# A change to a kernel

A Trainium2 kernel in Tile. Each change is traced through the code before it is run; then its result is given, and at the end why.

## The inputs

From the reference program:

~~~python
kernel_name = 'mk_recurrent_d1_jaxref_r8_1856e0'
~~~

The reference program's inputs, by name, type and shape:

~~~text
L0_attn_x: float32 [2, 1024, 512]
L0_attn_w_qkv: float32 [1536, 512]
L0_attn_b_qkv: float32 [1536]
L0_attn_w_out: float32 [512, 512]
L0_attn_b_out: float32 [512]
L0_ffn_w_gate: float32 [8, 170, 64]
L0_ffn_w_up: float32 [8, 170, 64]
L0_ffn_w_down: float32 [8, 64, 170]
~~~

## The kernel

This version passes the check below. Parts that the changes do not touch are left out, as marked.

~~~python
from contextlib import ExitStack
import numpy as np
import concourse.bass as bass
import concourse.tile as tile
from concourse import mybir
from concourse.masks import make_identity
from concourse._compat import with_exitstack
F32 = mybir.dt.float32
F32R = mybir.dt.float32r
AF = mybir.ActivationFunctionType
ALU = mybir.AluOpType
AX = mybir.AxisListType
PSUM = bass.MemoryType.PSUM
DRAM = bass.MemoryType.DRAM
P = 128
B, S, D = 2, 1024, 512
NT = B * S
H, HD = 32, 16
NG = H // 4
KD = D // P
C8, H8 = D // 8, 170
HID = 8 * H8
NM = (HID + P - 1) // P
EPS = 1e-5
BIG = 1e30
LOW = 2.0**100
ROW_M, ROW_A = 16, 17
NR = 128
_TRIPLES = [(1, 2, 3), (1, 4, 5), (1, 7, 6), (2, 4, 6), (2, 5, 7), (3, 4, 7), (3, 6, 5)]
# ... lines 30 to 45 left out
TERMS = octonion_terms()
class InOrder:
    def __init__(self, tc, engine, held):
        self._tc, self._engine, self._held = tc, engine, held
    def __getattr__(self, name):
        issue = getattr(self._engine, name)
        def held(*args, **kwargs):
            ins = issue(*args, **kwargs)
            return self._tc.keep_in_program_order(ins) if self._held else ins
        return held
# ... lines 56 to 74 left out
):
    nc = tc.nc
    held = [True]
    act_, dve_, pool_, sp_ = (
        InOrder(tc, engine, held) for engine in (nc.scalar, nc.vector, nc.gpsimd, nc.sync)
    )
    def pe(ins):
        return tc.keep_in_program_order(ins)
    NP = NG // 2
    VC = HD + 1
    TT = NT // P
    const = ctx.enter_context(tc.tile_pool(name="const", bufs=1))
    dram = ctx.enter_context(tc.tile_pool(name="dram", bufs=1, space=DRAM))
    spill = ctx.enter_context(tc.tile_pool(name="spill", bufs=2, space=DRAM))
    aw = ctx.enter_context(tc.tile_pool(name="aw", bufs=1))
    wqp = ctx.enter_context(tc.tile_pool(name="wqp", bufs=1))
    stg = ctx.enter_context(tc.tile_pool(name="stg", bufs=2))
    vp = ctx.enter_context(tc.tile_pool(name="vp", bufs=2))
    pp = ctx.enter_context(tc.tile_pool(name="pp", bufs=3))
    op = ctx.enter_context(tc.tile_pool(name="op", bufs=2))
    wk = ctx.enter_context(tc.tile_pool(name="wk", bufs=2))
    ps_e = ctx.enter_context(tc.tile_pool(name="ps_e", bufs=2, space=PSUM))
    ps_x = ctx.enter_context(tc.tile_pool(name="ps_x", bufs=1, space=PSUM))
    ps_o = ctx.enter_context(tc.tile_pool(name="ps_o", bufs=1, space=PSUM))
    ps_m = ctx.enter_context(tc.tile_pool(name="ps_m", bufs=2, space=PSUM))
    ident = const.tile([P, P], F32, name="ident")
    make_identity(nc, ident)
    eps = const.tile([P, 1], F32, name="eps")
    dve_.memset(eps, EPS)
    ones = const.tile([64, P], F32, name="ones")
    dve_.memset(ones, 1.0)
    xnT = const.tile([P, KD, NT], F32, name="xnT")
    att = dram.tile([TT, P, D], F32, name="att")
    proj = dram.tile([TT, P, D], F32, name="proj")
    al_dram = dram.tile([2, H, S], F32, name="al_dram")
    signs_dram = dram.tile([2, 64, HID], F32, name="signs_dram")
    mw = dram.tile([NM, P, 4, P], F32, name="mw")
    wq_raw, wq_tiles = {}, {}
    def load_wq(gp, eng):
        t = wqp.tile([P, 2, KD, 2, 4, 32], F32, tag="wqr", name=f"wqr_{gp[0]}_{gp[1]}")
        for n in range(2):
            eng.dma_start(
                out=t[:, n].rearrange("p k w h e -> p (k w h e)"), in_=wqk[2 * gp[1] + n]
            )
        wq_raw[gp] = t
    def compact_wq(gp):
        t = wq_raw.pop(gp)
        w = wqp.tile([P, KD, 2, P], F32, tag="wq", name=f"wq_{gp[0]}_{gp[1]}")
        for n in range(2):
            for k in range(KD):
                pool_.tensor_copy(
                    w[:, k, :, n * 64 : (n + 1) * 64].rearrange("p w (h d) -> p w h d", d=HD),
                    t[:, n, k, :, :, 0:HD],
                )
        wq_tiles[gp] = w
    q_ring, k_ring = [], []
    def add_ring(pool, qs, ks):
        for n in range(qs):
            q = pool.tile([P, 4, 512], F32R, name=f"q_stack{len(q_ring)}")
            pool_.memset(q[64:128].bitcast(F32), 0.0)
            pool_.memset(q[64:66].bitcast(F32), 1.0)
            q_ring.append(q)
        for n in range(ks):
            k = pool.tile([P, 4, 512], F32R, name=f"k_stack{len(k_ring)}")
            eng = pool_ if k_ring else dve_
            eng.memset(k[64:128].bitcast(F32), -1.0)
            k_ring.append(k)
    wv_tiles = {}
    def load_wv(n):
        w = wqp.tile([P, KD, D // 2], F32, tag="wv", name=f"wv_{n}")
        sp_.dma_start(
            out=w,
            in_=wv.rearrange("(k p) n -> p k n", p=P)[:, :, n % 2 * 256 : n % 2 * 256 + 256],
        )
        wv_tiles[n] = w
    bqk_sb = aw.tile([P, 2 * NG + 1], F32, name="bqk_sb")
    bv_sb = aw.tile([P, D], F32, name="bv_sb")
    mask = aw.tile([P, 512], F32, name="mask")
    bo_sb = aw.tile([P, D], F32, name="bo_sb")
    scale = {n: aw.tile([P, 3], F32, name=f"sc_{n}") for n in "gud"}
    early = ctx.enter_context(tc.tile_pool(name="early", bufs=1))
    wop = ctx.enter_context(tc.tile_pool(name="wop", bufs=1))
    wo_sb = []
    x_tiles = {}
    def load_x(t, eng):
        tag = ("ot", "ot", "oT", "oT", "y", "y", "posb", "scr")[t if t < 8 else 2 + t % 4]
        xt = wk.tile([P, D], F32, tag=tag, name=f"xt_{t}", bufs=1 if t in (6, 7) else 2)
        eng.dma_start(out=xt, in_=x[t * P : (t + 1) * P, :])
        x_tiles[t] = xt
    al = pp.tile([P, 2, S], F32, tag="p", name="al")[0:H]
    act_.dma_start(out=al[:, 0], in_=calibi)
    warm = wk.tile([64, 1], F32, tag="rs1", name="warm")
    act_.activation(warm, ones[:, 0:1], AF.Sqrt)
    for t in range(4):
        load_x(t, sp_)
    load_wq((0, 0), sp_)
    for t in range(4, 8):
        load_x(t, sp_)
    for n in range(2):
        pool_.dma_start(
            out=bqk_sb[n * 64 : n * 64 + 64, 1 - n : 1 - n + 2 * NG],
            in_=bqk.rearrange("(i d) c -> i d c", d=32)[:, 0:HD, :],
        )
    add_ring(early, 1, 1)
    xn_tiles = {}
    moments = {}
    def measure(t, n):
        if t % n == 0:
            moments[t // n * n] = wk.tile([P, n, 2], F32, tag=f"mv{n}", name=f"mv_{t}")
        mv = moments[t // n * n]
        st = wk.tile([P, 6], F32, tag="lst", name=f"lst_{t}")
        dve_.bn_stats(st, x_tiles[t])
        dve_.bn_aggr(mv[:, t % n, :], st)
    def deviation(t, n):
        mv = moments[t]
        sd = wk.tile([P, n], F32, tag=f"sd{n}", name=f"sd_{t}")
        act_.activation(sd, mv[:, :, 1], AF.Sqrt, bias=eps)
        moments[t] = mv, sd
    def factors(t, n):
        mv, sd = moments[t]
        rs = wk.tile([P, n], F32, tag=f"rs{n}", name=f"rs_{t}")
        dve_.reciprocal(rs, sd)
        nb = wk.tile([P, n], F32, tag=f"nb{n}", name=f"nb_{t}")
        dve_.scalar_tensor_tensor(nb, mv[:, :, 0], -1.0, rs, ALU.mult, ALU.mult)
        moments[t] = rs, nb
# ... lines 200 to 212 left out
    mask_r = aw.tile([P, 1, P], F32R, name="mask_r")
    ident_r = aw.tile([P, P], F32R, name="ident_r")
    def make_mask():
        pool_.tensor_copy(ident_r, ident)
        pool_.memset(mask_r.bitcast(F32), 0.0)
        pool_.affine_select(
            out=mask_r,
            in_=mask_r.bitcast(F32),
            pattern=[[0, 1], [1, P]],
            compare_op=ALU.is_ge,
            fill=-LOW,
            base=0,
            channel_multiplier=-1,
        )
    assert all(j == i ^ k for (i, k), (j, _) in TERMS.items())
    sgn = {n: const.tile([P, 4, 8], F32, name=f"sgn_{n}") for n in "id"}
    def make_signs():
        for n, term in (("i", lambda r, c: TERMS[r, c][1]), ("d", lambda r, c: TERMS[c, r][1])):
            pool_.memset(sgn[n], 1.0)
            for row in range(8):
                for col in range(8):
                    if term(row, col) < 0:
                        lo = (row % 2) * 64
                        pool_.memset(sgn[n][lo : lo + 64, row // 2, col : col + 1], -1.0)
    w_tiles = {}
    def load_weight(src, name, eng):
        home, tag = (pp, "p") if name == "g" else (vp, "v")
        w = home.tile([P, 8, H8], F32, tag=tag, name=f"w_{name}")
        eng.dma_start(out=w[0:64].rearrange("p j o -> p (j o)"), in_=src)
        pairs = src.rearrange("p (j s o) -> p j s o", s=2, o=H8)
        swapped = w[64:128].rearrange("p (j s) o -> p j s o", s=2)
        for n in range(2):
            eng.dma_start(out=swapped[:, :, n, :], in_=pairs[:, :, 1 - n, :])
        w_tiles[name] = w
    def ternary_sum(name):
        w = w_tiles[name][0:64].rearrange("p j o -> p (j o)")
        part = wk.tile([64, 1], F32, tag="wsum", name=f"wsum_{name}")
        dve_.tensor_reduce(part, w, AX.X, ALU.add, apply_absolute_value=True)
        w_tiles[name, "sum"] = part
    def ternary_total(name):
        tot = ps_m.tile([P, 512], F32, tag="m", name=f"tot_{name}")
        part = w_tiles.pop((name, "sum"))
        pe(nc.tensor.matmul(tot[:, 0:1], lhsT=ones, rhs=part, start=True, stop=True))
        sc = scale[name]
        n = 1.0 / (64 * HID)
        dve_.tensor_scalar_mul(sc[:, 0:1], tot[:, 0:1], n)
        dve_.tensor_scalar_mul(sc[:, 1:2], sc[:, 0:1], 0.5)
        dve_.tensor_scalar_mul(sc[:, 2:3], sc[:, 0:1], -0.5)
    def ternary_signs(name):
        w = w_tiles[name].rearrange("p j o -> p (j o)")
        sc = scale[name]
        q = wop.tile([P, HID], F32, tag="wo", name=f"q_{name}")
        dve_.tensor_scalar(q, w, sc[:, 2:3], None, ALU.is_lt)
        dve_.scalar_tensor_tensor(w, w, sc[:, 1:2], q, ALU.is_gt, ALU.subtract)
    def keep_signs(n, name):
        sp_.dma_start(
            out=signs_dram[n], in_=w_tiles[name][0:64].rearrange("p j o -> p (j o)")
        )
    nat = {}
    def expand_down(kp, half):
        if half == 0:
            nat[kp] = wop.tile([P, 8, H8], F32, tag="wo", name=f"m_d_{kp}")
        for k in range(4 * half, 4 * half + 4):
            act_.activation(
                nat[kp][:, k, :],
                w_tiles["d"][:, k ^ kp * 2, :],
                AF.Identity,
                scale=sgn["d"][:, kp, k : k + 1],
            )
    def turn_down(kp, first):
        m = nat[kp].rearrange("p k o -> p (k o)")
        last = min(first + 4, NM)
        pt = ps_m.tile([P, 4, P], F32, tag="m", name=f"ptd_{kp}_{first}")
        for mt in range(first, last):
            fs = min(P, HID - mt * P)
            pe(nc.tensor.transpose(pt[:fs, mt - first, :], m[:, mt * P : mt * P + fs], ident))
        md = wk.tile([P, 4, P], F32R, tag="ot", name=f"md_{kp}_{first}")
        full = min(last, HID // P) - first
        act_.copy(md[:, 0:full, :], pt[:, 0:full, :])
        pool_.dma_start(
            out=mw[first : first + full, :, kp, :].rearrange("m p n -> p m n"),
            in_=md[:, 0:full, :].bitcast(F32),
        )
        if last == NM:
            fs = HID - (NM - 1) * P
            act_.copy(md[:fs, full, :], pt[:fs, full, :])
            pool_.dma_start(out=mw[NM - 1, 0:fs, kp, :], in_=md[:fs, full, :].bitcast(F32))
    def alibi_parts():
        for n in range(2):
            if n == 0:
                part = wop.tile([P, S], F32R, tag="wo", name="al_high")[0:H, :]
                dve_.tensor_copy(part, al[:, 0])
                high = part
            else:
                part = al[:, 1].bitcast(F32R)
                dve_.tensor_tensor(part, al[:, 0], high.bitcast(F32), ALU.subtract)
            sp_.dma_start(out=al_dram[n], in_=part.bitcast(F32))
    def norm_item(t):
        home, tag = (ps_x, f"x{t % 3}") if t < 8 else (ps_m, "m")
        pt = home.tile([P, KD, P], F32, tag=tag, name=f"ptx_{t}")
        xn = xn_tiles.pop(t)
        for c in range(KD):
            pe(nc.tensor.transpose(pt[:, c, :], xn[:, c * P : (c + 1) * P], ident))
        act_.copy(xnT[:, :, t * P : (t + 1) * P], pt)
    def q_of(b, g, half):
        return q_ring[(2 * (b * NG + g) + half) % 4]
    def k_of(b, g, half):
        return k_ring[(2 * (b * NG + g) + half) % 5]
    v_tiles, parts = {}, {}
    def begin_v(b, hh):
        v_tiles[b, hh] = vp.tile([P, 8, 16 * VC + 16], F32, tag="v", name=f"v_{b}_{hh}")
        pool_.memset(v_tiles[b, hh], 1.0)
    def v_items(b, hh):
        box = {}
        def product(kt, c):
            if (b, hh) not in v_tiles:
                begin_v(b, hh)
            if c == 0:
                box[kt] = ps_m.tile([P, 512], F32, tag="m", name=f"pv_{b}_{hh}_{kt}")
            ps = box[kt]
            pe(
                nc.tensor.matmul(
                    ps[:, 0:256],
                    lhsT=xnT[:, c, b * S + kt * P : b * S + (kt + 1) * P],
                    rhs=wv_tiles[2 * b + hh][:, c, :],
                    start=(c == 0),
                    stop=(c == KD - 1),
                )
            )
            if (kt, c) == (7, KD - 1) and 2 * b + hh < 2 * B - 1:
                load_wv(2 * b + hh + 1)
            if c == KD - 1:
                dve_.tensor_tensor(
                    v_tiles[b, hh][:, kt, 0 : 16 * VC].rearrange("p (h e) -> p h e", e=VC)[
                        :, :, 0:HD
                    ],
                    ps[:, 0:256].rearrange("p (h d) -> p h d", d=HD),
                    bv_sb[:, hh * 256 : (hh + 1) * 256].rearrange("p (h d) -> p h d", d=HD),
                    ALU.add,
                )
        return [
            (431, lambda kt=kt, c=c: product(kt, c), "v" if c == KD - 1 else None)
            for kt in range(8)
            for c in range(KD)
        ]
    def qk_items(b, gp):
        box = {}
        def product(which, c, kt):
            if (which, c, kt) == (0, 0, 0):
                if (b, gp) not in wq_tiles:
                    compact_wq((b, gp))
                parts[b, gp] = [
                    spill.tile([2, P, S], F32, tag=f"sp{w}", name=f"sp_{b}_{gp}_{w}")
                    for w in range(2)
                ]
            if kt == 0:
                box["ps"] = ps_m.tile([P, 512], F32, tag="m", name=f"pqk_{b}_{gp}_{which}_{c}")
            ps = box["ps"]
            pe(
                nc.tensor.matmul(
                    ps,
                    lhsT=wq_tiles[b, gp][:, kt, which, :],
                    rhs=xnT[:, kt, b * S + c * 512 : b * S + (c + 1) * 512],
                    start=(kt == 0),
                    stop=(kt == KD - 1),
                )
            )
            n = b * NP + gp + 1
            if (which, c, kt) == (1, 1, KD - 1) and n < B * NP:
                load_wq((n // NP, n % NP), sp_)
            if kt < KD - 1:
                return
            bias = bqk_sb[:, 1 + 2 * (which * NP + gp) :][:, 0:1]
            st = stg.tile([P, 2, 512], F32R, tag="st", name=f"st_{b}_{gp}_{which}_{c}")
            act_.activation(st[:, 0, :], ps, AF.Identity, bias=bias)
            dve_.scalar_tensor_tensor(
                st[:, 1, :], ps, bias, st[:, 0, :].bitcast(F32), ALU.add, ALU.subtract
            )
            sp_.dma_start(
                out=parts[b, gp][which][:, :, c * 512 : (c + 1) * 512].rearrange(
                    "l p n -> p l n"
                ),
                in_=st.bitcast(F32),
            )
        return [
            (858, lambda w=w, c=c, kt=kt: product(w, c, kt), "qk" if kt == KD - 1 else None)
            for w in range(2)
            for c in range(2)
            for kt in range(KD)
        ]
    def heads(t, l, g, first, n):
        lo = (g % 2) * 64
        return t[l, lo : lo + 64, first : first + n].rearrange("(h d) n -> d h n", d=HD)
    def fill_k(b, g, half):
        k = k_of(b, g, half)
        for r in range(4):
            sp_.dma_start(
                out=k[r * HD : (r + 1) * HD].bitcast(F32),
                in_=heads(parts[b, g // 2][1], r % 2, g, half * 512, 512),
            )
        sp_.dma_start(
            out=k[64:66].bitcast(F32),
            in_=al_dram[:, 4 * g : 4 * g + 4, half * 512 : half * 512 + 512],
        )
    def fill_q(b, g, half):
        q = q_of(b, g, half)
        for r in range(4):
            sp_.dma_start(
                out=q[r * HD : (r + 1) * HD].bitcast(F32),
                in_=heads(parts[b, g // 2][0], r // 2, g, half * 512, 512),
            )
    x_banks = [0]
    def max_items(b, g, qc):
        tiles = {}
        def begin():
            for name in ("left", "mx")[1 - qc :]:
                tiles[name] = wk.tile([P, 4, 4], F32, tag=name, name=f"{name}_{b}_{g}_{qc}")
        def products(tl, first, count, c, n):
            x_banks[0] += 1
            ps = ps_x.tile(
                [P, 512], F32, tag=f"x{x_banks[0] % 3}", name=f"s1_{b}_{g}_{4 * qc + tl}_{c}_{first}"
            )
            for j in range(count):
                pe(
                    nc.tensor.matmul(
                        ps[:, j * n : (j + 1) * n],
                        lhsT=q_of(b, g, qc)[0 : NR - 2, first + j, tl * P : (tl + 1) * P],
                        rhs=k_of(b, g, c)[0 : NR - 2, first + j, :n],
                        start=True,
                        stop=True,
                    )
                )
            return ps[:, 0 : count * n].rearrange("p (h n) -> p h n", n=n)
        def left(tl, i):
            if (tl, i) == (0, 0):
                begin()
            ps = products(tl, i, 1, 0, 512)
            dve_.tensor_reduce(tiles["left"][:, tl, i : i + 1], ps, AX.X, ALU.max)
        def diagonal(tl, first, count):
            if (qc, tl, first) == (0, 0, 0):
                begin()
            n = (tl + 1) * P
            ps = products(tl, first, count, qc, n)
            block = ps[:, :, tl * P : n]
            dve_.tensor_tensor(
                block,
                block,
                mask[:, 384:512].rearrange("p (h n) -> p h n", h=1).to_broadcast([P, count, P]),
                ALU.add,
            )
            dve_.tensor_reduce(
                tiles["mx"][:, tl, first : first + count], ps, AX.X, ALU.max
            )
        items = []
        for tl in range(4):
            if qc:
                for i in range(4):
                    items.append((1, 512, False, lambda tl=tl, i=i: left(tl, i)))
            count = (4, 2, 1, 1)[tl]
            for i in range(0, 4, count):
                items.append(
                    (
                        count,
                        (tl + 1) * P,
                        True,
                        lambda tl=tl, i=i, count=count: diagonal(tl, i, count),
                    )
                )
        return items, tiles
    def split_max(b, g, qc, tiles):
        mx = tiles["mx"]
        if qc:
            dve_.tensor_tensor(mx, mx, tiles["left"], ALU.max)
        rm = wk.tile([P, 4, 2, 4], F32, tag="rm", name=f"rm_{b}_{g}_{qc}")
        tiles["rm"] = rm
        dve_.tensor_copy(rm[:, :, 0, :].bitcast(F32R), mx)
        dve_.tensor_tensor(rm[:, :, 1, :], mx, rm[:, :, 0, :], ALU.subtract)
    def place_max(b, g, qc, tiles):
        q = q_of(b, g, qc)
        ps = ps_m.tile([P, 512], F32, tag="m", name=f"pm_{b}_{g}_{qc}")
        for tl in range(4):
            pe(
                nc.tensor.transpose(
                    ps[0:8, tl * P : (tl + 1) * P],
                    tiles["rm"][:, tl].rearrange("p l h -> p (l h)"),
                    ident,
                )
            )
        mr = wk.tile([8, 512], F32R, tag="mr", name=f"mr_{b}_{g}_{qc}", bufs=1)
        act_.copy(mr, ps[0:8, :])
        for n in range(2):
            pool_.dma_start(
                out=q[NR - 2 + n : NR - 1 + n].bitcast(F32),
                in_=mr[4 * n : 4 * n + 4, :].bitcast(F32),
            )
    p_tiles, po_tiles = {}, {}
    def cells_of(qc):
        d = 4 * qc
        return [((kt, 0, 512),) for kt in range(d)] + [
            ((d, 0, 512),),
            ((d + 1, 0, 384), (d + 3, 384, 128)),
            ((d + 2, 0, 256),),
        ]
    def banks_of(qc):
        found = []
        for n, cell in enumerate(cells_of(qc)):
            if cell[0][2] == 256:
                for i in (0, 2):
                    found.append((n, i, [(cell[0][0], i + j, 256 * j, 256) for j in range(2)]))
            else:
                for i in range(4):
                    found.append((n, i, [(kt, i, c0, w) for kt, c0, w in cell]))
        return found
    def exp_step(b, g, qc, n, i, pieces):
        q = q_of(b, g, qc)
        if i == 0:
            p_tiles[b, g, qc, n] = pp.tile(
                [P, 4, 512], F32, tag="p", name=f"p_{b}_{g}_{qc}_{n}"
            )
        ps = ps_e.tile([P, 512], F32, tag="e", name=f"s2_{b}_{g}_{qc}_{n}_{i}")
        for kt, h, c0, w in pieces:
            pe(
                nc.tensor.matmul(
                    ps[:, c0 : c0 + w],
                    lhsT=k_of(b, g, kt // 4)[0:NR, h, kt % 4 * P : (kt % 4 + 1) * P],
                    rhs=q[0:NR, h, 512 - w : 512],
                    start=(c0 == 0),
                    stop=(kt < 4 * qc),
# ... lines 541 to 545 left out
    def mask_step(ps, pieces):
        if len(pieces) == 1:
            out, rhs = ps[:, 0:P], mask_r[:, 0, :]
        else:
            step = pieces[1][2]
            out = ps.rearrange("p (c n) -> p c n", n=P)[:, 0 :: step // P, :]
            rhs = mask_r.to_broadcast([P, 2, P])
        pe(nc.tensor.matmul(out, lhsT=ident_r, rhs=rhs, start=False, stop=True))
    def exp_of(b, g, qc, n, i, ps):
        p = p_tiles[b, g, qc, n].rearrange("p h n -> p (h n)")
        c = i * 512 if n < 4 * qc + 2 else i * 256
        act_.activation(p[:, c : c + 512], ps, AF.Exp, scale=0.25)
    def value_step(b, g, qc, n, cell):
        last = 4 * qc + 2
        if n == 0:
            po_tiles[b, g, qc] = ps_o.tile([P, 512], F32, tag="po", name=f"po_{b}_{g}_{qc}")
        po = po_tiles[b, g, qc]
        v = v_tiles[b, g // 4]
        p = p_tiles.pop((b, g, qc, n)).rearrange("p h n -> p (h n)")
        part = 256 if n == last else 512
        for kt, c0, w in cell:
            for i in range(4):
                h = (g % 4) * 4 + i
                pe(
                    nc.tensor.matmul(
                        po[32 * i : 32 * i + 32, 512 - w : 512],
                        lhsT=v[:, kt, h * VC : h * VC + 32],
                        rhs=p[:, i * part + c0 : i * part + c0 + w],
                        start=(n == 0),
                        stop=(n == last),
                    )
                )
        if n == last:
            posb = wk.tile([P, 512], F32, tag="posb", name=f"posb_{b}_{g}_{qc}", bufs=1)
            act_.copy(posb, po)
            po_tiles[b, g, qc] = posb
    def normalise(b, g, qc):
        posb = po_tiles.pop((b, g, qc))
        o = op.tile([P, 4, 64], F32, tag="o", name=f"o_{b}_{g}_{qc}")
        pt = ps_m.tile([P, 4, 4, 32], F32, tag="m", name=f"pt_{b}_{g}_{qc}")
        for tl in range(4):
            pe(
                nc.tensor.transpose(
                    pt[:, tl, :, :].rearrange("p h e -> p (h e)"),
                    posb[:, tl * P : (tl + 1) * P],
                    ident,
                )
            )
        rl = wk.tile([P, 4, 4, 1], F32, tag="rl", name=f"rl_{b}_{g}_{qc}")
        dve_.reciprocal(rl, pt[:, :, :, HD : HD + 1])
        dve_.tensor_tensor(
            o.rearrange("p t (h d) -> p t h d", d=HD),
            pt[:, :, :, 0:HD],
            rl.to_broadcast([P, 4, 4, HD]),
            ALU.mult,
        )
        n = b * (S // P) + 4 * qc
        sp_.dma_start(
            out=att[n : n + 4, :, g * 64 : (g + 1) * 64].rearrange("t p n -> p t n"), in_=o
        )
    def out_items(b, qc):
        turned, fetched, box = {}, {}, {}
        def fetch(t):
            ot = wk.tile([P, D], F32, tag="ot", name=f"ot_{b}_{t}")
            sp_.dma_start(out=ot, in_=att[b * (S // P) + t])
            fetched[t] = ot
        def turn(t):
            ot = fetched.pop(t)
            turned_out[0] += 1
            pt = ps_m.tile([P, 512], F32, tag="m", name=f"pot_{b}_{t}")
# ... lines 616 to 623 left out
            oT = wk.tile([P, KD, P], F32, tag="oT", name=f"oT_{b}_{t}")
            act_.copy(oT.rearrange("p c q -> p (c q)"), pt)
            turned[t] = oT
        def product(t, c):
            n = b * (S // P) + t
            if c == 0:
                box["now"] = ps_m.tile([P, 512], F32, tag="m", name=f"pout_{n}")
            ps = box["now"]
            pe(
                nc.tensor.matmul(
                    ps,
                    lhsT=turned[t][:, c, :],
                    rhs=wo_sb[0][:, c, :],
                    start=(c == 0),
                    stop=(c == KD - 1),
                )
            )
            if c < KD - 1:
                return
            y = wk.tile([P, D], F32, tag="y", name=f"y_{n}")
            dve_.tensor_tensor(y, ps, bo_sb, ALU.add)
            sp_.dma_start(out=proj[n], in_=y)
        def first():
            fetch(4 * qc)
            fetch(4 * qc + 1)
        def go_on(t):
            if t % 4 < 2:
                fetch(t + 2)
            turn(t + 1)
        items = []
        for t in range(4 * qc, 4 * qc + 4):
            if t % 4 == 0:
                items.append((436, lambda t=t: turn(t), "t"))
            if t % 4 < 3:
                items.append((436, lambda t=t: go_on(t), "t"))
            for c in range(KD):
                items.append(
                    (858, lambda t=t, c=c: product(t, c), "out" if c == KD - 1 else None)
                )
        return items, first
    units = [(b, g, qc) for b in range(B) for g in range(NG) for qc in range(2)]
    units[-2:] = units[:-3:-1]
    NU = len(units)
# ... lines 667 to 669 left out
    for _, _, qc in units:
        cells_at.append(cells_at[-1] + 4 * qc + 3)
    banks_at = [exps.index(next(e for e in exps if e[0] == u)) for u in range(NU)]
    maxs, mtiles = [], []
    for u in range(NU):
        its, t = max_items(*units[u])
        mtiles.append(t)
        maxs += [(u, n, len(its), *it) for n, it in enumerate(its)]
    size = [4 * (1280 + 2048 * qc) for _, _, qc in units]
    at = [sum(size[:u]) for u in range(NU + 1)]
    at += [at[-1] + size[0], at[-1] + 2 * size[0]]
    side = []
    def add(items, first, last, ok):
        first, last = max(first, -1), max(last, -1)
        lo, hi = (at[u] if u >= 0 else int(u * size[1]) for u in (first, last))
        total = sum(it[0] for it in items)
        done = 0
        for it in items:
            side.append((lo + (hi - lo) * done / total, ok, it))
            done += it[0]
    E, V, M = [0], [0], [0]
# ... lines 691 to 694 left out
    def unit_of(lst, n):
        return lst[n][0] if n < len(lst) else NU
    for b in range(B):
        for hh in range(2):
# ... lines 699 to 702 left out
            add(
# ... lines 704 to 706 left out
                lambda n=n: not weights_left()
                and unit_of(vals, V[0]) >= 8 * (n - 1)
                and (n < 2 or not waits_x()),
            )
        for gp in range(2 - 2 * b, NP):
            n = b * NP + gp
            u = 4 * n
            add(
                qk_items(b, gp),
                u - 6 if n > 1 else -1,
                u - 3,
                lambda b=b, n=n: n < 2 or fills[0] >= 4 * (2 * n - 2) and (b == 0 or not waits_x()),
            )
        for n, qc in enumerate((0, 1) if b + 1 < B else (1, 0)):
            u = (b + 1) * 2 * NG + n
            first, last = (u - 1, u) if b + 1 == B else (u + 8 + 4 * n, u + 12 + 4 * n)
            its, fetch = out_items(b, qc)
            fetches[b, NG - 1, qc] = fetch
            add(
                its if b < B - 1 else last_outs.extend(its) or [],
                first,
                last,
                lambda k=(b, NG - 1, qc): k in fetched and fetched[k] <= now[0],
            )
    behind = []
    def weights_left():
        return "weights" not in known
    def waits_x():
        return any(it[2] == "x" or it[2] and it[2][0] == "n" for it in behind)
    order = sorted(range(len(side)), key=lambda n: side[n][0])
    firsts, seen = [], set()
    for n in order:
        if n in seen:
            continue
        k = n
        while k > 0 and side[k - 1][2][2] is None:
            k -= 1
        while True:
            if k not in seen:
                seen.add(k)
                firsts.append(k)
            if side[k][2][2] is not None:
                break
# ... lines 750 to 753 left out
    def put(items):
        lead_in.extend((-1, None, it) for it in items)
    def quick(emit):
        lead_in.append((-1, None, (0, emit, "none")))
    def later(emit, model=None, need=None, cost=0, kind="none"):
        behind.append((emit, model, need, cost, kind, int(begin[0] * (size[0] + size[1]) / 2)))
    def set_known(key, t):
        known[key] = t
    def load_later(w, name):
        later(
            lambda: load_weight(w, name, sp_),
            lambda: set_known(("l", name), now[0] + 16000),
            ("k", name),
        )
    begin = [0]
    def weight(name):
        later(
            lambda: ternary_sum(name),
            lambda: set_known(("s", name), run_dve(now[0], 1600)),
            ("l", name),
        )
        later(lambda: ternary_total(name), None, ("s", name), 60)
        later(
            lambda: ternary_signs(name),
            lambda: set_known(("w", name), run_dve(now[0] + 200, 3000)),
        )
    def spread(kp, half):
        later(
            lambda: expand_down(kp, half),
            lambda: set_known(
                ("e", kp), run_act(max(now[0], known["w", "d"]), 1300)
            ),
        )
    def more_tokens(t0):
        for t in range(t0, t0 + 4):
            later(
                lambda t=t: measure(t, 4),
                lambda t=t: set_known(("m", t), run_dve(max(now[0], known["x"]), 900)),
                "x",
            )
# ... lines 794 to 805 left out
    def load_wo():
        wo_sb.append(wop.tile([P, KD, D], F32, tag="wo", name="wo_sb"))
        pool_.dma_start(out=bo_sb, in_=bo.partition_broadcast(P))
        pool_.dma_start(out=wo_sb[0], in_=wo.rearrange("(k p) n -> p k n", p=P))
    idle = ps_e.tile([P, 512], F32, tag="e", name="idle")
    def busy(n):
        for _ in range(n):
            pe(nc.tensor.matmul(idle[:, 0:P], lhsT=ident, rhs=ident, start=True, stop=True))
    busy(20)
    qk, vs = qk_items(0, 0), v_items(0, 0)
    def issue(items):
        for _, emit, _ in items:
            emit()
    def stat(t):
        measure(t, 1)
        deviation(t, 1)
    def rest(t, eng=None):
        factors(t, 1)
        normal(t, 1, eng)
# ... lines 825 to 844 left out
    load_wv(0)
    sp_.dma_start(out=mask[:, 384:512], in_=cmask[:, 384:512])
    sp_.dma_start(out=bv_sb, in_=bv.partition_broadcast(P))
    stat(4)
    measure(5, 1)
# ... lines 850 to 858 left out
    deviation(7, 1)
    load_weight(wg, "g", sp_)
    norm_item(4)
    norm_item(5)
    rest(7, dve_)
    issue(qk[8:12])
    norm_item(6)
    norm_item(7)
    add_ring(early, 0, 1)
    add_ring(early, 1, 0)
    begin_v(0, 0)
    add_ring(early, 2, 3)
    make_signs()
    put(qk[4:8] + qk[12:16])
    quick(lambda: compact_wq((0, 1)))
    due = [int(size[0] * n / len(vs)) for n in range(len(vs))]
    lead_in += [(d // 4, None, it) for d, it in zip(due, vs)]
    head_v = len(lead_in)
    lead_in += [(size[0] + 4 * d, None, it) for d, it in zip(due[::2], qk_items(0, 1))]
    known["l", "g"] = 36000
    known["k", "u"] = 42000
    load_later(wu, "u")
    weight("g")
    later(lambda: keep_signs(0, "g"))
    begin[0] = 0.6
    weight("u")
    later(lambda: keep_signs(1, "u"), lambda: set_known(("k", "d"), max(now[0], known["w", "u"]) + 9000))
    load_later(wd, "d")
    begin[0] = 1.2
    weight("d")
    for kp in range(4):
        begin[0] = 1.4 + 0.3 * kp
        spread(kp, 0)
        spread(kp, 1)
        for f in range(0, NM, 4):
            later(lambda kp=kp, f=f: turn_down(kp, f), None, ("e", kp), 436, "t")
    later(lambda: set_known("weights", 0))
    for t0 in (8, 12):
        begin[0] = 3 if t0 == 8 else 5.4
        later(
            lambda t0=t0: [load_x(t, sp_) for t in range(t0, t0 + 4)],
            lambda: set_known("x", now[0] + 9000),
        )
        begin[0] += 0.4
        more_tokens(t0)
    begin[0] = 10
    later(load_wo)
    side = [(d, ok or (lambda: True), it) for d, ok, it in lead_in + side]
    done_qk = [2]
    HEAD = 21500.0
    SWITCH = {
        ("R", "V"): 95,
        ("F", "V"): 95,
        ("V", "R"): 200,
        ("V", "F"): 100,
    }
    START, END = 210, 160
    SOON = 80
    RUN = 1800
    HELD = 1e12
    now, kind = [HEAD], ["F"]
    act, dve = [0.0], [0.0]
    e_free, x_free, m_free = [0.0] * 2, [0.0] * 3, [0.0] * 2
    o_free = [0.0]
    p_ready, placed, fill_at = {}, {}, []
    link = [0.0]
    turns, norms = [], []
    S_ = [0]
    def take(pool):
        pool.sort()
        return pool
    def run_pe(k, ready, cost):
        now[0] = max(ready, now[0] + SWITCH.get((kind[0], k), 0)) + cost
        kind[0] = k
    def run_act(t, cost):
        act[0] = max(act[0], t) + cost
        return act[0]
    def run_dve(t, cost):
        dve[0] = max(dve[0], t) + cost
        return dve[0]
    qk_done = [HEAD + 4500]
    def try_fill():
        n, part = divmod(fills[0], 4)
        if n >= B * NG or len(qk_done) <= (n // 2 + 1 if n > 1 else part // 2):
            return
        if n == 0 and now[0] < qk_done[part // 2] - 4000:
            return
        if unit_of(exps, E[0]) < 2 * (n - 2) + (0, 1, 2, 2)[part]:
            return
        (fill_q if part % 2 else fill_k)(n // NG, n % NG, part // 2)
        fills[0] += 1
        link[0] = max(now[0], link[0], qk_done[n // 2 + 1 if n > 1 else part // 2]) + (4500 if n else 3000)
        fill_at.append(link[0] + 2500)
    def try_fetch():
        for n, k in enumerate(fetches):
            if k in fetched or k not in stored or stored[k] > now[0]:
                continue
            if turned_out[0] == 4 * n:
                fetches[k]()
                fetched[k] = now[0] + 6000
    def next_max(pos):
        if M[0] == len(maxs):
            return []
        u, n, count, heads_in, cost, diagonal, emit = maxs[M[0]]
        fill = 4 * (u // 2) + 1 + 2 * units[u][2]
        if fills[0] <= fill or n == 0 and u >= 2 and u - 2 not in placed:
            return []
        def go():
            emit()
            M[0] += 1
            run_pe("R", ready, heads_in * max(cost * 0.417 + 18, 108))
            end = run_dve(
                now[0] + START,
                heads_in * cost * 1.04 + 70 + (heads_in * 135 + 70) * diagonal,
            )
            take(x_free)[0] = end + END
            if n == count - 1:
                split_max(*units[u], mtiles[u])
                turns.append((u, run_dve(end, 500) + END))
        mpos = at[u] + (at[u + 1] - at[u]) * n / count
        lead = size[1] + size[0] * 0.6
        ready = max(fill_at[fill], min(x_free))
        return [(ready, 4 if mpos < pos + lead else 5.5, 0, go)]
    def next_exp():
        if E[0] == len(exps):
            return []
        u, n, i, pieces = exps[E[0]]
        diagonal = n >= 4 * units[u][2]
        if u not in placed or V[0] < cells_at[u] + n - 2:
            return []
        def after(ps):
            exp_of(*units[u], n, i, ps)
            end = run_act(now[0] + START, 485)
            take(e_free)[0] = end + END
            if i == (3 if len(pieces) == 1 or pieces[0][3] == 384 else 2):
                p_ready[cells_at[u] + n] = end + END
        def go():
            ps = exp_step(*units[u], n, i, pieces)
            E[0] += 1
            cost = sum(max(w * 0.417 + 18, 108) for _, _, _, w in pieces)
            run_pe("R", ready, cost + (60, 120)[len(pieces) - 1] * diagonal)
            after(ps)
        ready = max(placed[u] if n == 0 and i == 0 else 0, min(e_free))
        return [(ready, 5, 0, go)]
    def next_turn():
        found = []
        if turns:
            u, t = turns[0]
            def go(u=u):
                turns.pop(0)
                place_max(*units[u], mtiles[u])
                run_pe("F", ready, 436)
                take(m_free)[0] = run_act(now[0] + START, 500)
                placed[u] = m_free[0] + 6000
            ready = max(t, min(m_free))
            found.append((ready, 1, 0, go))
        if norms:
            u, t = norms[0]
            def go(u=u):
                norms.pop(0)
                normalise(*units[u])
                run_pe("F", t2, 436)
                take(m_free)[0] = run_dve(now[0] + START, 600)
                stored[units[u]] = m_free[0] + 5000
            t2 = max(t, min(m_free))
            found.append((t2, 2, 0, go))
        return [f for f in found if f[0] < HELD]
    def next_value():
        if V[0] == len(vals) or V[0] not in p_ready or not V[0] and S_[0] < head_v:
            return []
        u, n, cell = vals[V[0]]
        last = 4 * units[u][2] + 2
        def go():
            value_step(*units[u], n, cell)
            V[0] += 1
            run_pe("V", ready, sum(w * 1.668 + 40 for _, _, w in cell))
            if n == last:
                o_free[0] = run_act(now[0] + START, 480) + END
                norms.append((u, o_free[0]))
        ready = max(p_ready[V[0]], o_free[0] if n == 0 else 0)
        if n % 2 == 0 and n < last and V[0] + 2 >= E_cell():
            ready = max(ready, p_ready.get(V[0] + 1, HELD) - 800)
        return [(ready, 0, 0, go)] if ready < HELD else []
    def E_cell():
        if E[0] == len(exps):
            return 0
        u, n, i, _ = exps[E[0]]
        return cells_at[u] + n
    def next_side(pos):
# ... lines 1048 to 1052 left out
        def go():
# ... lines 1054 to 1065 left out
            elif what == "qk":
                end = run_dve(run_act(now[0] + START, 600), 700)
                done_qk[0] += 1
                if done_qk[0] % 4 == 0:
                    qk_done.append(end + 4000)
            elif what == "t":
                end = run_act(now[0] + START, 500)
# ... lines 1073 to 1076 left out
        for k in need:
            ready = max(ready, known[k] + 100)
        return [(ready, 3 if pos >= due else 7, cost, go)]
    def next_behind(pos):
# ... lines 1081 to 1083 left out
        def go():
            behind.pop(0)
            emit()
            if model:
                model()
            if not cost:
                return
            run_pe("F", ready, cost)
            if what == "t":
                take(m_free)[0] = run_act(now[0] + START, 500)
        ready = known.get(need, 0) + 100
        if cost:
            ready = max(ready, 0 if what == "none" and HELD in m_free else min(m_free))
        return [(ready, 0.5 if not cost else 4.5, 0, go)] if ready < HELD else []
    def step():
# ... lines 1099 to 1101 left out
        def soon(found):
            return [f for f in found if f[0] <= now[0] + SOON and f[1] < 7]
        scores = next_max(pos) + next_exp()
        scores.sort(key=lambda f: (max(f[0], now[0] + SOON), f[1]))
        if kind[0] == "R" and soon(scores):
            scores[0][3]()
            return True
        rest = next_value() + next_turn() + next_side(pos) + next_behind(pos)
        rest.sort(key=lambda f: (max(f[0], now[0] + SOON), f[1]))
        if soon(rest) and (left[0] > 0 or not soon(scores)):
            left[0] -= rest[0][2]
            rest[0][3]()
# ... lines 1114 to 1121 left out
    def fetch_signs():
        w_again.append(wqp.tile([P, 8, H8], F32, tag="wqr", name="w_again_0"))
        w_again.append(vp.tile([P, 8, H8], F32, tag="v", name="w_again_1"))
        for n, w in enumerate(w_again):
            pairs = signs_dram[n].rearrange("p (j s o) -> p j s o", s=2, o=H8)
            swapped = w[64:128].rearrange("p (j s) o -> p j s o", s=2)
            sp_.dma_start(out=w[0:64].rearrange("p j o -> p (j o)"), in_=signs_dram[n])
            for m in range(2):
                sp_.dma_start(out=swapped[:, :, m, :], in_=pairs[:, :, 1 - m, :])
    left = [RUN]
    while E[0] < len(exps) or V[0] < len(vals) or S_[0] < len(side) or norms or behind:
        try_fill()
        try_fetch()
        if not w_again and unit_of(exps, E[0]) >= NU - 5:
            fetch_signs()
        if not step():
# ... lines 1138 to 1141 left out
    for t in [
# ... lines 1143 to 1149 left out
        vp.tile([P, 4, 3 * P], F32R, tag="v", name="fw_7"),
    ] + [pp.tile([P, 4, 512], F32R, tag="p", name=f"fw_{n}") for n in (8, 9, 10)]:
        t = t.rearrange("p h n -> p (h n)")[:, 0 : 12 * P]
        fw.append(t.rearrange("p (s n) -> p s n", n=P))
    halves, downs = {}, {}
    def split(tb):
# ... lines 1156 to 1158 left out
        else:
            if "odd" not in halves:
                halves["odd"] = (
                    wqp.tile([P, KD, 512], F32R, tag="wqr", name="xh_odd"),
                    vp.tile([P, KD, 512], F32R, tag="v", name="xl_odd"),
# ... lines 1164 to 1168 left out
    def load_fw(mt):
        fs = min(P, HID - mt * P)
        sp_.dma_start(out=fw[mt][:fs, 8:12, :].bitcast(F32), in_=mw[mt, 0:fs])
    def expand_in(mt):
        fs = min(P, HID - mt * P)
# ... lines 1174 to 1187 left out
    def gate_up(tb, mt):
        fs = min(P, HID - mt * P)
        pg = ps_x.tile([P, 512], F32, tag="x0", name=f"pg_{tb}_{mt}")
        pu = ps_x.tile([P, 512], F32, tag="x1", name=f"pu_{tb}_{mt}")
        for n0, ps in ((0, pg), (4, pu)):
            for kt in range(KD):
                for n, part in enumerate(halves[tb]):
                    pe(
                        nc.tensor.matmul(
                            ps[:fs, :],
                            lhsT=fw[mt][:, n0 + kt, 0:fs],
                            rhs=part[:, kt, :],
                            start=(kt == 0 and n == 0),
                            stop=(kt == KD - 1 and n == 1),
                        )
                    )
        sg = wk.tile([P, 512], F32, tag="oT", name=f"sg_{tb}_{mt}")
        act_.activation(sg[:fs, :], pg[:fs, :], AF.Silu, scale=scale["g"][:fs, 0:1])
        h = wk.tile([P, 512], F32, tag="y", name=f"h_{tb}_{mt}")
# ... lines 1207 to 1210 left out
        hs = home.tile([P, 2, 512], F32R, tag=tag, name=f"hs_{tb}_{mt}")
# ... lines 1212 to 1215 left out
    def down(tb, mts):
        if mts[0] == 0:
            homes = [(ps_m, "m")] * 2 if tb % 2 else [(ps_x, "x2"), (ps_o, "po")]
            homes += [(ps_e, "e")] * 2
            downs[tb] = [
                home.tile([P, 512], F32, tag=tag, name=f"pd_{tb}_{st}")
# ... lines 1222 to 1228 left out
        for st, ks in steps:
            pd = downs[tb][st]
            for k in ks:
                mt = mts[k]
                fs = min(P, HID - mt * P)
                for n in range(2):
                    pe(
                        nc.tensor.matmul(
                            pd,
                            lhsT=hs[k][:fs, n, st * P : (st + 1) * P],
                            rhs=fw[mt][:fs, 8:12, :].rearrange("p s n -> p (s n)"),
                            start=(mt == 0 and n == 0),
                            stop=(mt == NM - 1 and n == 1),
                        )
                    )
        if mts[-1] < NM - 1:
            return
        more = wqp.tile([P, 2, D], F32, tag="wv", name=f"ga_more_{tb}")
        for st, pd in enumerate(downs[tb]):
            n = tb * 4 + st
            ga = more[:, st - 2, :] if st > 1 else wk.tile([P, D], F32, tag="oT", name=f"ga_{n}")
            act_.activation(ga, pd, AF.Silu, scale=scale["d"][:, 0:1])
            y = wk.tile([P, D], F32, tag="ot" if st > 1 else "y", name=f"y2_{n}")
            dve_.tensor_tensor(y, ga, s_tiles[st], ALU.mult)
            eng = dve_ if st % 2 else pool_
            eng.tensor_tensor(y, y, wo_sb[0][:, st, :], ALU.add)
            sp_.dma_start(out=out[n * P : (n + 1) * P, :], in_=y)
    def load_rest(tb):
        s_tiles[:] = [bv_sb, mask] + [
            wk.tile([P, D], F32, tag=tag, name=f"s_{tag}_{tb}", bufs=1) for tag in ("scr", "posb")
        ]
        for st in range(4):
            sp_.dma_start(out=s_tiles[st], in_=proj[tb * 4 + st])
        sp_.dma_start(
            out=wo_sb[0],
            in_=x[tb * 512 : (tb + 1) * 512, :].rearrange("(s p) n -> p s n", p=P),
        )
    def fetch_last():
        for n, k in enumerate(fetches):
            if k not in fetched and turned_out[0] == 4 * n:
                fetches[k]()
                fetched[k] = 0
# ... lines 1271 to 1278 left out
    for n, (tb, mt) in enumerate(work):
        if n + 2 < NM:
            expand_in(n + 2)
        if mt == NM - 2 and tb + 1 < NT // 512:
            split(tb + 1)
        if mt == (8 if tb else 9):
            load_rest(tb)
        gate_up(tb, mt)
        if 2 <= n < len(work) - 1:
            down(work[n - 2][0], [work[n - 2][1]])
        if n >= 1 and last_outs:
            while True:
                _, emit, kind = last_outs.pop(0)
# ... lines 1292 to 1296 left out
def _constants():
# ... lines 1298 to 1306 left out
    ).astype(np.float32)
    sel = np.zeros((P, 2, 4, HD), np.float32)
    for i in range(4):
        sel[32 * i + HD, 0, i, :] = 1.0
        for d in range(HD):
            sel[32 * i + d, 1, i, d] = 1.0
    return {
# ... lines 1314 to 1318 left out
def _layout(i):
    a = {k: np.asarray(v) for k, v in i.items()}
    w, bias = a["L0_attn_w_qkv"], a["L0_attn_b_qkv"]
    wqk = np.zeros((NG, P, KD, 2, 4, 32), w.dtype)
    wqk[..., :HD] = w[: 2 * D].reshape(2, NG, 4, HD, KD, P).transpose(1, 5, 4, 0, 2, 3)
    bqk = np.zeros((4, 32, 2, NG), bias.dtype)
    bqk[:, :HD] = bias[: 2 * D].reshape(2, NG, 4, HD).transpose(2, 3, 0, 1)
    bqk[:, ROW_A, 0, :] = 1.0
    bqk[:, ROW_M, 1, :] = -1.0
# ... lines 1328 to 1340 left out
def kernel(**inputs):
# ... lines 1342 to 1345 left out
    for name, v in _layout(inputs).items():
        v = np.ascontiguousarray(v)
        arrays[f"in_{name}_dram"] = v
        args.append(
            nc.dram_tensor(
# ... lines 1351 to 1353 left out
    args.append(nc.dram_tensor("out_0_dram", (NT, D), F32, kind="ExternalOutput").ap())
# ... lines 1355 to 1359 left out
~~~

## The check

Each version is built for the chip and then run in the instruction-level simulator with its race detector on. The run must end, and the outputs must be finite and agree with the reference within bounds. A version can fail by a data race, a semaphore race, a deadlock, NaN or inf, wrong values, a read of memory that it has not written, or a refusal by the build. The simulator fills memory that was never written with NaN and refuses most reads of bytes that still belong to an earlier tile. Tile gives a tile its slot at its first write; tiles of one tag take their slots in the order in which the code first writes them, while other ready work may be reordered; a deadlock over slots is found when the kernel is built. The race detector takes semaphore waits and drains, with what follows from them, as order. Queue order serves between TensorE's matmuls and transposes, except in the row-tile case below; on another engine it does not order a compute instruction's write after an earlier compute instruction's read, whatever the distance. It also counts as data races, when nothing orders them, two engines on one PSUM bank and 32-partition quadrant, reads included; two matmuls from different row tiles of one tiling mode into one bank and quadrant; and two Pool instructions in which different Q7 cores both read or both write the same 16 partitions, the cores being counted from each operand's start partition. A wait on an engine's compute instruction covers its earlier compute instructions. Most reads of SBUF or PSUM bytes last written under another tensor's name are refused, padding included.

## Change 1, to the kernel above

~~~diff
--- before.py
+++ after.py
@@ -436,8 +436,8 @@
                 pe(
                     nc.tensor.matmul(
                         ps[:, j * n : (j + 1) * n],
-                        lhsT=q_of(b, g, qc)[0 : NR - 2, first + j, tl * P : (tl + 1) * P],
-                        rhs=k_of(b, g, c)[0 : NR - 2, first + j, :n],
+                        lhsT=q_of(b, g, qc)[64*((first+j)%2):64*((first+j)%2)+64, first + j, tl * P : (tl + 1) * P],
+                        rhs=k_of(b, g, c)[64*((first+j)%2):64*((first+j)%2)+64, first + j, :n],
                         start=True,
                         stop=True,
                     )
~~~

### Trace

1. The diff has one hunk, in `products` of `max_items`. `lhsT` moves from rows `0 : NR - 2` (0..125) of the q stack to `64*((first+j)%2)` plus 64 rows, so an even head reads rows 0..63 and an odd head rows 64..127. `rhs` on the k stack changes the same way. The output `ps[:, j*n:(j+1)*n]`, the tags x0..x2, `start=True, stop=True` and the column ranges stay as they were.

2. Shapes and legality. Both operands start at partition 0 or at partition 64, both span 64 partitions and both are F32R. `lhsT` has 128 columns and `rhs` n ≤ 512. Partition 64 is a legal row position, and the two operands agree on it. No space changes. Nothing here gives the build a reason to refuse.

3. Are rows 64..127 written? `add_ring` does `pool_.memset(q[64:128]..., 0.0)` and then sets 64:66 to 1.0. For k it does `memset(k[64:128]..., -1.0)`, and `fill_k` overwrites 64:66 with the alibi parts. Rows 0..63 come from four DMAs of HD = 16 rows each. All bytes are written under their own names, so no unwritten read arises.

4. Which values result? The old product summed q·k over 0..63 with 1·alibi over 64..65; q's rows 66..125 were zero. Now head 0 gets q·k without alibi, and head 1 gets alibi alone plus q rows 126..127 times -1. Those two rows are zero the first time. `q_of` uses 4 slots, so unit (0,2,0) reuses slot 0, where `place_max` of unit (0,0,0) left its maxima through `out=q[NR - 2 + n : NR - 1 + n]`. The stale maxima now enter odd heads.

5. Does a wrong maximum cancel? `exp_step` still contracts `0:NR`, and `normalise` divides by the sum in column HD, so any finite shift cancels unless Exp overflows or every term underflows. The alibi is one row per head over S = 1024 key positions. `calibi` comes from `_constants`, which is left out, so its size is not known. A steep head could give inf or 0/0, but this stays possible rather than shown.

6. New read of rows 126..127 against the `place_max` DMA on the Pool queue. The ring tiles are tracked by Tile, so the DMA write waits for the earlier matmul reads and a later read waits for the write. `split_max` also depends on the reductions that follow these matmuls. This suspicion closes on tile tracking.

7. Where do the outputs go on TensorE? A contraction of 126 rows took the full array height. A contraction of 64 at partitions 0 and 64 makes two row tiles of one tiling mode, at rows 0 and 64, each with 128 columns. First trip: `diagonal(0, 0, 4)` with qc = 0, tl = 0, n = 128, count = 4. One tile `ps` of 512 F32 is one 2 KiB bank:
   - j = 0: head 0, row tile 0, columns 0..127
   - j = 1: head 1, row tile 64, columns 128..255
   - j = 2: head 2, row tile 0, columns 256..383
   - j = 3: head 3, row tile 64, columns 384..511
   Each one writes all 128 partitions, hence all four quadrants of that bank.

8. Does anything order j = 0 and j = 1? `pe` only applies `keep_in_program_order`, which puts them next to each other on one queue. There is no semaphore wait between them, and the columns are disjoint. The Trainium skill's PSUM page says that different row tiles cannot access one bank at the same time, that software must synchronise them, and that at ≥4 fp32 columns per matmul it raises the collision error. Disjoint columns do not help, as the conflict goes by bank and quadrant. Queue order does not serve across row tiles. This is a race.

9. Other trips. tl = 1 has count 2 and n = 256: heads 0 and 1 again share a bank across row tiles, then heads 2 and 3. tl = 2 and 3, and `left`, have count 1, so one matmul has the bank to itself, and the next tile of the same tag waits for the DVE reduction of the old one. The clash therefore recurs in each unit at tl = 0 and 1, whatever the schedule.

10. Accumulation bits. Each matmul has `start=True` and clears the bank's bits, but none accumulates onto another, so no partial sum is lost. This point is harmless.

11. Weighing. The bank conflict between row tiles 0 and 64 is certain, and it is met in the first max products, before any Exp of the first unit. The missing alibi and the stale maxima could bring NaN, inf or wrong values only later, at Exp or after normalisation. The forecast is a data race on a PSUM bank.

Verdict before the run: it fails with a data race (chance of passing: 3 in 100).

### Result

The version failed with a data race.

~~~text
PsumBankConflict: PSUM bank conflict (core 0): PE WRITE(s1_0_0_0_0_0_535) and the earlier PE WRITE(s1_0_0_0_0_0_535) both use PSUM bank 3, partitions 0-31, and nothing orders them: the earlier instruction is PE instruction #92 and engine PE is only synchronized with PE instructions through #84. PSUM collision: two Tensor Engine matmuls from different row tiles (stationary operands at SBUF partitions 0 and 64, tiling mode 64x128) write the same PSUM bank quadrant (partitions 0-127 and 0-127) without ordering. The PE array runs different row tiles of one tiling mode concurrently; on trn2 this is NRT error 1004 (PSUM_COLLISION) at 4 or more fp32 columns per matmul and silently wrong sums at 1-2 columns.
Prior Instruction I-536 :  PE Matmult wait:S[DMAHW0_49]>=64 out=[dt.float32@s1_0_0_0_0_0_535_set:[[512, 128], [1, 128]]] in=[dt.float32r@k_stack0_151_set:[[2048, 64], [1, 128]], dt.float32r@q_stack0_148_set:[[2048, 64], [1, 128]]] start_tensor_calc=True stop_tensor_calc=True tile_size=(64, 128) tile_position=(0, 0) 
Current Instruction I-537 :  PE Matmult wait:S[DMAHW1_49]>=64 out=[dt.float32@s1_0_0_0_0_0_535_set+128:[[512, 128], [1, 128]]] in=[dt.float32r@k_stack0_151_set+131584:[[2048, 64], [1, 128]], dt.float32r@q_stack0_148_set+131584:[[2048, 64], [1, 128]]] start_tensor_calc=True stop_tensor_calc=True tile_size=(64, 128) tile_position=(64, 0) 
~~~

## Why change 1 failed

Another version passed the same check. Against the failing version:

~~~diff
--- before.py
+++ after.py
@@ -377,9 +377,6 @@
                     stop=(kt == KD - 1),
                 )
             )
-            n = b * NP + gp + 1
-            if (which, c, kt) == (1, 1, KD - 1) and n < B * NP:
-                load_wq((n // NP, n % NP), sp_)
             if kt < KD - 1:
                 return
             bias = bqk_sb[:, 1 + 2 * (which * NP + gp) :][:, 0:1]
@@ -394,6 +391,9 @@
                 ),
                 in_=st.bitcast(F32),
             )
+            n = b * NP + gp + 1
+            if (which, c, kt) == (1, 1, KD - 1) and n < B * NP:
+                load_wq((n // NP, n % NP), sp_)
         return [
             (858, lambda w=w, c=c, kt=kt: product(w, c, kt), "qk" if kt == KD - 1 else None)
             for w in range(2)
@@ -407,7 +407,7 @@
         k = k_of(b, g, half)
         for r in range(4):
             sp_.dma_start(
-                out=k[r * HD : (r + 1) * HD].bitcast(F32),
+                out=k[r:64:4].bitcast(F32),
                 in_=heads(parts[b, g // 2][1], r % 2, g, half * 512, 512),
             )
         sp_.dma_start(
@@ -418,7 +418,7 @@
         q = q_of(b, g, half)
         for r in range(4):
             sp_.dma_start(
-                out=q[r * HD : (r + 1) * HD].bitcast(F32),
+                out=q[r:64:4].bitcast(F32),
                 in_=heads(parts[b, g // 2][0], r // 2, g, half * 512, 512),
             )
     x_banks = [0]
@@ -436,8 +436,8 @@
                 pe(
                     nc.tensor.matmul(
                         ps[:, j * n : (j + 1) * n],
-                        lhsT=q_of(b, g, qc)[64*((first+j)%2):64*((first+j)%2)+64, first + j, tl * P : (tl + 1) * P],
-                        rhs=k_of(b, g, c)[64*((first+j)%2):64*((first+j)%2)+64, first + j, :n],
+                        lhsT=q_of(b, g, qc)[0 : NR - 2, first + j, tl * P : (tl + 1) * P],
+                        rhs=k_of(b, g, c)[0 : NR - 2, first + j, :n],
                         start=True,
                         stop=True,
                     )
@@ -947,8 +947,8 @@
             return
         (fill_q if part % 2 else fill_k)(n // NG, n % NG, part // 2)
         fills[0] += 1
-        link[0] = max(now[0], link[0], qk_done[n // 2 + 1 if n > 1 else part // 2]) + (4500 if n else 3000)
-        fill_at.append(link[0] + 2500)
+        link[0] = max(now[0], link[0], qk_done[n // 2 + 1 if n > 1 else part // 2]) + 2600
+        fill_at.append(link[0] + 2200)
     def try_fetch():
         for n, k in enumerate(fetches):
             if k in fetched or k not in stored or stored[k] > now[0]:
~~~

In `products`, the operands start at `64*((first+j)%2)` and span 64 partitions. Heads of different parity therefore use the row tiles at 0 and 64, in tiling mode 64x128.

The first `diagonal` call has count 4 and n = 128. It puts four matmuls into one 512-column F32 tile, which is one 2 KiB bank. I-536 (stationary partition 0) writes columns 0..127. I-537 (stationary partition 64) writes from `+128`. Both cover partitions 0-127.

`pe` gives program order only. The wait that I-537 carries is on a DMA semaphore. The message says PE is synchronized with PE only through #84, while I-536 is #92.

The deciding rule is in the skill's PSUM page and in the message: different row tiles must not access one bank together, and disjoint columns do not help.

The hunk that restores `[0 : NR - 2, ...]` cures the fault. A 126-row contraction is not split into two row tiles, so queue order serves, as it does in the original kernel. Restoring it also brings back the full sum.

A chip would be harmed too: both the skill page and the message give error 1004 at 4 or more fp32 columns, and these matmuls have 128.

The trace in hindsight. Steps 7 and 8 decided it, naming the same pair, j = 0 and j = 1. Step 8's "There is no semaphore wait between them" holds in the sense that matters, that no wait orders the two. I-537 does carry `wait:S[DMAHW1_49]>=64`, but it waits on a DMA and does not order I-536.

The result settles that disjoint columns of one bank still conflict. It leaves step 4's missing alibi and stale maxima not run. The code shows them, and the passing version has neither, since its products again span rows 0..125. Step 5's overflow rests on the left-out `_constants` and stays open.

To carry over. When a change moves matmul operands to different start partitions with a shorter contraction, work out the row tile of each matmul and check whether two of them write the same PSUM bank and quadrant with no completion wait on the earlier one.
